# A change to a kernel

A Trainium2 kernel in raw Bass for eight cores. Each change is traced through the code before it is run; then its result is given, and at the end why.

## The inputs

From the reference program:

~~~python
kernel_name = 'mk_recurrent_d1_jaxref_1024_83c431'
def setup_inputs(seed: int = 0):
    np.random.seed(seed)
    _w = jnp.asarray
    def _L0_attn_setup():
        import jax, jax.numpy as jnp
        import numpy as np
        D_MODEL = 1024
        NHEAD = 16
        HEAD_DIM = D_MODEL // NHEAD
        WINDOW = 128
        BATCH = 2
        SEQ = 4096
        def _sliding_window_attention(q, k, v, window):
            B, H, S, D = q.shape
            W = window
            nc = S // W
            qc = q.reshape(B, H, nc, W, D)
            kb = k.reshape(B, H, nc, W, D)
            vb = v.reshape(B, H, nc, W, D)
            kprev = jnp.pad(kb, ((0, 0), (0, 0), (1, 0), (0, 0), (0, 0)))[:, :, :-1]
            vprev = jnp.pad(vb, ((0, 0), (0, 0), (1, 0), (0, 0), (0, 0)))[:, :, :-1]
            k2 = jnp.concatenate([kprev, kb], axis=3)
            v2 = jnp.concatenate([vprev, vb], axis=3)
            scores = jnp.einsum('bhcid,bhcjd->bhcij', qc, k2) / jnp.sqrt(jnp.asarray(D, dtype=q.dtype))
            i = jnp.arange(W)[:, None]
            j = jnp.arange(2 * W)[None, :]
            band = (j >= i + 1) & (j <= i + W)
            c = jnp.arange(nc)[:, None, None]
            valid = band[None] & ((c > 0) | (j[None] >= W))
            neg_inf = jnp.asarray(-jnp.inf, dtype=scores.dtype)
            scores = jnp.where(valid[None, None], scores, neg_inf)
            attn = jax.nn.softmax(scores, axis=-1)
            out = jnp.einsum('bhcij,bhcjd->bhcid', attn, v2)
            return out.reshape(B, H, S, D)
        key = jax.random.key(seed)
        kx, kq, kk, kv, ko = jax.random.split(key, 5)
        scale = 0.02
        return {'x': jax.random.normal(kx, (BATCH, SEQ, D_MODEL), dtype=jnp.float32), 'Wq': jax.random.normal(kq, (D_MODEL, D_MODEL), dtype=jnp.float32) * scale, 'Wk': jax.random.normal(kk, (D_MODEL, D_MODEL), dtype=jnp.float32) * scale, 'Wv': jax.random.normal(kv, (D_MODEL, D_MODEL), dtype=jnp.float32) * scale, 'Wo': jax.random.normal(ko, (D_MODEL, D_MODEL), dtype=jnp.float32) * scale}
    _L0_attn_in = _L0_attn_setup()
    def _L0_ffn_setup():
        import jax, jax.numpy as jnp
        import numpy as np
        INT8_MAX = 127.0
        def _absmax_scale(x, axes):
            amax = jnp.max(jnp.abs(x), axis=axes, keepdims=True)
            return jnp.maximum(amax, 1e-12) / INT8_MAX
        key = jax.random.key(seed)
        k1, k2 = jax.random.split(key)
        lhs = jax.random.normal(k1, (4, 8192, 1024), dtype=jnp.float32)
        rhs = jax.random.normal(k2, (1024, 1024), dtype=jnp.float32)
        return {'lhs': lhs, 'rhs': rhs}
    _L0_ffn_in = _L0_ffn_setup()
    _d = {
        "L0_attn_x": _L0_attn_in["x"],
        "L0_attn_Wq": _L0_attn_in["Wq"],
        "L0_attn_Wk": _L0_attn_in["Wk"],
        "L0_attn_Wv": _L0_attn_in["Wv"],
        "L0_attn_Wo": _L0_attn_in["Wo"],
        "L0_ffn_rhs": _L0_ffn_in["rhs"],
    }
    _x0 = _d["L0_attn_x"]
    _d["L0_attn_x"] = jax.random.normal(jax.random.fold_in(jax.random.key(seed), 1), (16, 2048, 1024), dtype=_x0.dtype)
    del _x0
    return _d
~~~

## The kernel

This version passes the check below. Parts that the changes do not touch are left out, as marked.

~~~python
import numpy as np
import ml_dtypes
import concourse.bass as bass
import concourse.mybir as mybir
from concourse.bass_utils import run_bass_kernel_spmd
from contextlib import ExitStack
F32 = mybir.dt.float32
BF16 = mybir.dt.bfloat16
AF = mybir.ActivationFunctionType
ALU = mybir.AluOpType
AX = mybir.AxisListType
MAGIC = 12582912.0
NC = 32
NSEQ = 16
D = 1024
VW = 16 * 65
XS, XR, QLR, VR, NSM = 4, 3, 6, 6, 6
MEAN, VAR, VE, Y0, YT, RSTD, AMAX, MX, LSH, REC, SQN, BNS = 0, 1, 2, 3, 4, 5, 6, 7, 8, 9, 10, 12
SMW = 24
C_MAGIC, C_NHALF, C_RST, C_RAM, C_RSC, C_RS = 144, 146, 148, 156, 164, 176
NPRE, NTL = 6, 4
class Tokens:
    def __init__(self, named=None):
        self.count = {}
        self.named = named if named is not None else {}
        self.emit = named is not None
    def add(self, sem, n, tag):
        c = self.count.get(sem, 0) + n
        self.count[sem] = c
        if tag is not None:
            self.named[(sem, tag)] = c
def halves(k, *idx):
    return [(k, i, h) for i in idx for h in range(2)]
def slot_gaps(c):
    s = c // 2
    x = [("KQ"[c % 2 == 0], s + 1, g) for g in range(4)]
    v, f, o = halves("V", c + 2), halves("F", c), halves("O", c - 1)
    if c < 2:
        v = halves("V", c + 4)
        return [v[:1], [], v[1:], []]
    if c == 2:
        o0 = halves("O", 0)
        return [x[:2], x[2:] + o0[:1], o0[1:] + o[:1], o[1:] + f]
    if c == 3:
        return [x[:2], x[2:], f[:1], f[1:] + o]
    if c == NC - 2:
        return [f[:1], f[1:], o[:1], o[1:]]
    if c == NC - 1:
        return [f[:1], f[1:], o[:1] + [("TA", c, 0)], o[1:] + [("TA", c, 1)]]
    return [x[:2], x[2:] + v[:1], v[1:] + f[:1], f[1:] + o]
def pe_order():
    one = lambda gs: [("G", [g], range(8)) for g in gs]
    ks = lambda k, s: [(k, s, g) for g in range(4)]
    out = one(halves("TX", 0, 1))
    out += [("G", ks("Q", 0), range(5))] + one(halves("TX", 2)) + [("G", ks("Q", 0), range(5, 7))]
    out += one(halves("TX", 3)) + [("G", ks("Q", 0), range(7, 8))]
    out += one(ks("Q", 1)) + one(halves("TL", 0, 1))
    out += [("G", ks("K", 0), range(8))] + one(halves("TL", 2))
    out += one(ks("K", 1)) + one(halves("TL", 3))
    for h in range(2):
        out += one(halves("TR", *range(4 * h, 4 * h + 4)) + [("RS", 0, h), ("F", 0, h), ("F", 1, h)])
    out += [("G", halves("V", 0, 1), range(8))]
    out += one(halves("TX", 4) + halves("V", 2) + halves("TX", 5) + halves("V", 3))
    for c in range(NC):
        for b, gap in enumerate(slot_gaps(c)):
            out.append(("S", c, b))
            if b:
                out.append(("A", c, b - 1))
            elif c:
                out.append(("A", c - 1, 3))
            out += one(gap)
    last = halves("O", NC - 1)
    out += [("A", NC - 1, 3)] + one([("TA", NC - 1, 2)])
    out += [("G", [g], range(6)) for g in last] + one([("TA", NC - 1, 3)])
    out += [("G", [g], range(6, 8)) for g in last]
    return out
def evacuator(g):
    k, i, h = g
    if k in ("TX", "TL", "TR"):
        return "av"[h == 0]
    return "v" if k in "FO" else "a"
def build():
    nc = bass.Bass("TRN2", target_bir_lowering=False)
    dram = lambda n, shp, dt, k="ExternalInput": nc.dram_tensor(n, shp, dt, kind=k).ap()
    x_h = dram("x", [NC * 128, D], F32)
# ... lines 86 to 89 left out
    y_h = dram("y", [NC * 128, D], F32, "ExternalOutput")
    order = pe_order()
    groups = list(dict.fromkeys(g for o in order if o[0] == "G" for g in o[1]))
    early = [g for g in groups if g[0] in ("TX", "TL", "TR", "RS")]
    bank, before = {}, {}
    for r, gs in enumerate(([g for g in groups if g not in early], early)):
        for i, g in enumerate(gs):
            bank[g] = 4 * r + i % 4
            if i >= 4:
                before[g] = gs[i - 4]
    with ExitStack() as es:
        sb = lambda n, cols, dt: es.enter_context(nc.sbuf_tensor(n, [128, cols], dt))
# ... lines 102 to 109 left out
        qt = [sb(f"qt{i}", 2048, BF16) for i in range(2)]
        kt = [sb(f"kt{i}", 2048, BF16) for i in range(2)]
        vv = [sb(f"vv{i}", VW, BF16) for i in range(VR)]
        ee = [sb(f"ee{i}", 1024, BF16) for i in range(4)]
        ao = [sb(f"ao{i}", 1024, BF16) for i in range(2)]
        aot = [sb(f"aot{i}", 1024, BF16) for i in range(2)]
# ... lines 116 to 122 left out
        sm = sb("sm", 192, F32)
        ps = lambda n, cols: es.enter_context(nc.psum_tensor(n, [128, cols], F32))
        pj = [ps(f"pj{i}", 512) for i in range(4)]
        psc = ps("psc", 1024)
        pav = [ps(f"pav{i}", 512) for i in range(2)]
        banks = [p[:] for p in pj + pav] + [psc[:, 0:512], psc[:, 512:1024]]
# ... lines 129 to 133 left out
        S = {n: es.enter_context(nc.semaphore("s_" + n)) for n in names}
# ... lines 135 to 137 left out
        def op(fn, sem=None, tag=None, n=1):
            if tok[0].emit:
                i = fn()
                if sem is not None:
                    i.then_inc(S[sem], n)
            if sem is not None:
                tok[0].add(sem, n, tag)
        def need(eng, sem, tag):
            if tok[0].emit:
                eng.wait_ge(S[sem], tok[0].named[(sem, tag)])
        def landed(eng, sem, nth):
            if tok[0].emit:
                eng.wait_ge(S[sem], 16 * (nth + 1))
        def own(eng, sem):
            if tok[0].emit:
                eng.wait_ge(S[sem], tok[0].count[sem])
        def col(c, k, n=1):
            b = (c % NSM) * SMW + k
            return sm[:, b:b + n]
        def view(t, off, *dims):
            return bass.AP(t, off, [[t.shape[1], 128]] + [list(d) for d in dims])
        stage = [gg[0], gg[1], zb, tb, xr[0], xr[1], xr[2], tb]
        rst_bf = [aot[0], aot[1], ao[0], ao[1]]
        def emptied(eng, g):
            need(eng, evacuator(g), ("ev",) + g)
        def load_x(sync, c):
            if c >= XS:
                need(sync, "v", ("ql", c - XS))
            op(lambda: sync.dma_start(xs[c % XS][:], x_h[c * 128:(c + 1) * 128, :]), f"lx{c % XS}", c, 16)
        def load_xr(sync, c):
# ... lines 168 to 179 left out
        def t_ql(sync, c):
            need(sync, "v", ("ql", c))
            if c >= QLR:
                need(sync, "t", ("F", c - QLR, 1))
            op(lambda: sync.dma_start_transpose(view(qlt[c % QLR], 0, (128, 8), (1, 128)),
                                                view(qlr[c % 2], 0, (128, 8), (1, 128))), f"tql{c % 2}", c, 16)
        def t_ao(sync, c):
            need(sync, "v", ("norm", c, 3))
            need(sync, "t", ("O", c - 2, 1) if c >= 2 else ("TR", 4 + c, 1))
            op(lambda: sync.dma_start_transpose(view(aot[c % 2], 0, (128, 8), (1, 128)),
                                                view(ao[c % 2], 0, (128, 8), (1, 128))), f"tao{c % 2}", c, 16)
        def store(sync, c):
            need(sync, "p", ("add", c, 1))
            op(lambda: sync.dma_start(y_h[c * 128:(c + 1) * 128, :], xr[c % XR][:]), f"st{c % XR}", c, 16)
        def store_last(sync):
            c = NC - 1
            for h, sem in enumerate((f"st{c % XR}", "stl")):
                need(sync, "pv"[h], ("add", c, h))
                op(lambda h=h: sync.dma_start(y_h[c * 128:(c + 1) * 128, h * 512:(h + 1) * 512],
                                              xr[c % XR][:, h * 512:(h + 1) * 512]), sem, c, 16)
        def load_rh(sync, i):
            if i == 7:
                need(sync, "p", ("rcast", 3))
            op(lambda: sync.dma_start(stage[i][:], rhst_h[i * 128:(i + 1) * 128, :]), f"rh{i % 7}", i, 16)
        def emit_sync(sync):
            for c in range(4):
                load_x(sync, c)
            landed(sync, "wk5", 0)
            for i in range(8):
                load_rh(sync, i)
            for c in range(4, 7):
                load_x(sync, c)
            for c in range(NC):
                if c:
                    t_ao(sync, c - 1)
                if 2 <= c < NC - 5:
                    load_x(sync, c + 5)
                if c:
                    load_xr(sync, c - 1)
                if c >= 2:
                    store(sync, c - 2)
                if 2 <= c < NC - 4:
                    t_xn(sync, c + 4)
                if c < NC - 4:
                    t_ql(sync, c + 4)
            load_xr(sync, NC - 1)
            store(sync, NC - 2)
            store_last(sync)
            for i in range(XR):
                landed(sync, f"st{i}", (NC - 1 - i) // XR)
            landed(sync, "stl", 0)
        def bn(v, c):
            landed(v, f"lx{c % XS}", c // XS)
            for h in range(2):
                op(lambda h=h: v.bn_stats(col(c, BNS + 6 * h, 6), xs[c % XS][:, h * 512:(h + 1) * 512]), "v")
            own(v, "v")
            op(lambda: v.bn_aggr(col(c, MEAN, 2), col(c, BNS, 12)), "v", ("bn", c))
        def ev_t(eng, g):
# ... lines 238 to 249 left out
            n = 256 if k == "TA" else 512
            src = banks[bank[g]][:, 0:n // 2].bitcast(BF16).rearrange("p (k t) -> p k t", t=128)
            if evacuator(g) == "v":
                op(lambda: eng.tensor_copy(dst, src), "v", ("ev",) + g)
            else:
                op(lambda: eng.copy(dst, src), "a", ("ev",) + g)
        def xn(v, c):
            need(v, "p", ("rstd", c))
            if 2 <= c < NPRE + 2:
                need(v, "t", ("TX", c - 2, 1))
            elif c >= 2:
                landed(v, f"txn{c % 2}", (c - 2 - NPRE) // 2)
            op(lambda: v.tensor_scalar(xnr[c % 2][:], xs[c % XS][:], col(c, MEAN), col(c, RSTD),
                                       ALU.subtract, ALU.mult), "v", ("xn", c))
        def amax(v, c):
            need(v, "a", ("cen", c))
            op(lambda: v.reduce_max(col(c, AMAX), xs[c % XS][:], AX.X, apply_absolute_value=True), "v")
            need(v, "p", ("rstd", c))
            own(v, "v")
            op(lambda: v.tensor_scalar(col(c, MX), col(c, AMAX), col(c, RSTD), 1e-12, ALU.mult, ALU.max), "v")
            own(v, "v")
            op(lambda: v.reciprocal(col(c, REC), col(c, MX)), "v")
            op(lambda: v.tensor_scalar_mul(col(c, LSH), col(c, MX), 0.5 / 127.0), "v", ("lsh", c))
            own(v, "v")
            op(lambda: v.tensor_scalar(col(c, SQN), col(c, REC), -127.0, col(c, RSTD), ALU.mult, ALU.mult),
               "v", ("sq", c))
        def ql(v, c):
            need(v, "a", ("qp", c))
            if 2 <= c < NTL + 2:
                need(v, "t", ("TL", c - 2, 1))
            elif c >= 2:
                landed(v, f"tql{c % 2}", (c - 2 - NTL) // 2)
            op(lambda: v.tensor_scalar(qlr[c % 2][:], xs[c % XS][:], -MAGIC, None, ALU.add), "v", ("ql", c))
# ... lines 283 to 294 left out
        def norm(v, c, b):
# ... lines 296 to 303 left out
            op(lambda: v.tensor_tensor(view(ao[c % 2], b * 256, (64, 4), (1, 64)), view(p, 0, (66, 4), (1, 64)),
                                       bass.AP(sm, C_RS + 4 * (b % 2), [[192, 128], [1, 4], [0, 64]]), ALU.mult),
               "v", ("norm", c, b))
        def zev(v, c, h):
            need(v, "t", ("F", c, h))
            if c == 0:
                emptied(v, ("RS", 0, h))
                need(v, "p", ("rcast", 3))
            else:
                need(v, "v", ("g", c - 1, h))
            op(lambda: v.scalar_tensor_tensor(zz[h], banks[bank["F", c, h]], col(c, LSH),
                                              rsb[:, h * 512:(h + 1) * 512], ALU.mult, ALU.mult),
               "v", ("ev", "F", c, h))
        def gate(v, c, h):
            need(v, "a", ("tanh", c, h))
            g = gg[c % 2][:, h * 512:(h + 1) * 512]
            op(lambda: v.scalar_tensor_tensor(g, g, 1.0, zz[h], ALU.add, ALU.mult), "v", ("g", c, h))
        def t1(v, c, h):
            need(v, "t", ("O", c, h))
            need(v, "v", ("g", c, h))
            need(v, "p", ("add", c - 1, h) if c else ("rcast", 7))
            op(lambda: v.tensor_tensor(tt[h], banks[bank["O", c, h]], gg[c % 2][:, h * 512:(h + 1) * 512],
                                       ALU.mult), "v", ("ev", "O", c, h))
        def add_last(v):
# ... lines 328 to 331 left out
            op(lambda: v.tensor_tensor(r, tt[1], r, ALU.add), "v", ("add", c, 1))
        def rabs(v, i):
            landed(v, f"rh{i % 7}", i // 7)
            op(lambda: v.reduce_max(sm[:, C_RAM + i:C_RAM + i + 1], stage[i][:], AX.X,
                                    apply_absolute_value=True), "v")
        def rscale(v, i):
            ram, rsc, rst = [sm[:, o + i:o + i + 2] for o in (C_RAM, C_RSC, C_RST)]
            own(v, "v")
            op(lambda: v.tensor_scalar(ram, ram, 1e-12, None, ALU.max), "v")
            own(v, "v")
            op(lambda: v.reciprocal(rsc, ram), "v")
            op(lambda: v.tensor_scalar_mul(rst, ram, 1.0 / 127.0), "v")
            own(v, "v")
            op(lambda: v.tensor_scalar_mul(rsc, rsc, 127.0), "v", ("rsc", i))
        def rdiag(v, h):
            need(v, "v", ("rsc", 4 * h + 2))
            if h == 0:
                landed(v, "li", 0)
            op(lambda: v.tensor_tensor(view(rsb, h * 512, (128, 4), (1, 128)), view(ident, 0, (0, 4), (1, 128)),
                                       bass.AP(sm, C_RST + 4 * h, [[192, 128], [1, 4], [0, 128]]), ALU.mult),
               "v", ("rdiag", h))
        def evac_v(v, g):
            k, i, h = g
            if k == "F":
                zev(v, i, h)
            elif k == "O":
                t1(v, i, h)
            elif evacuator(g) == "v":
                ev_t(v, g)
        def emit_vector(v):
            op(lambda: v.memset(sm[:, C_MAGIC:C_MAGIC + 1], MAGIC), "v")
            op(lambda: v.memset(sm[:, C_NHALF:C_NHALF + 1], -0.5), "v", ("const", 0))
            op(lambda: v.memset(ones[:], 1.0), "v", ("const", 1))
            for i in range(VR):
                op(lambda i=i: v.memset(view(vv[i], 64, (65, 16)), 1.0), "v", ("ones", i))
            bn(v, 0)
            bn(v, 1)
            xn(v, 0)
            xn(v, 1)
            evac_v(v, ("TX", 0, 0))
            evac_v(v, ("TX", 1, 0))
            bn(v, 2)
            bn(v, 3)
            xn(v, 2)
            xn(v, 3)
            amax(v, 0)
            evac_v(v, ("TX", 2, 0))
            evac_v(v, ("TX", 3, 0))
            ql(v, 0)
            amax(v, 1)
            ql(v, 1)
            amax(v, 2)
            evac_v(v, ("TL", 0, 0))
            ql(v, 2)
            amax(v, 3)
            evac_v(v, ("TL", 1, 0))
            ql(v, 3)
            evac_v(v, ("TL", 2, 0))
            rabs(v, 0)
            rabs(v, 1)
            rscale(v, 0)
            evac_v(v, ("TL", 3, 0))
            rabs(v, 2)
            rabs(v, 3)
            rscale(v, 2)
            rdiag(v, 0)
            evac_v(v, ("TR", 0, 0))
            evac_v(v, ("TR", 1, 0))
            rabs(v, 4)
            evac_v(v, ("TR", 2, 0))
            rabs(v, 5)
            rscale(v, 4)
            evac_v(v, ("TR", 3, 0))
            rabs(v, 6)
            zev(v, 0, 0)
            rabs(v, 7)
            rscale(v, 6)
            rdiag(v, 1)
            gate(v, 0, 0)
            zev(v, 1, 0)
            evac_v(v, ("TR", 4, 0))
            evac_v(v, ("TR", 5, 0))
            gate(v, 1, 0)
            evac_v(v, ("TR", 6, 0))
            evac_v(v, ("TR", 7, 0))
            bn(v, 4)
            zev(v, 0, 1)
            xn(v, 4)
            gate(v, 0, 1)
            zev(v, 1, 1)
            bn(v, 5)
            xn(v, 5)
            gate(v, 1, 1)
            evac_v(v, ("TX", 4, 0))
            evac_v(v, ("TX", 5, 0))
            extra = {(0, 1): [(amax, 4)], (0, 3): [(ql, 4)], (1, 1): [(amax, 5)], (1, 3): [(ql, 5)]}
            held, gates = None, []
            for c in range(NC):
                ln = 2 <= c < NC - 4
                for b, gap in enumerate(slot_gaps(c)):
                    if held:
                        evac_v(v, held)
                        if held[0] == "F":
                            gates.append(held[1:])
# ... lines 436 to 464 left out
            add_last(v)
        def cen(a, c):
            need(a, "v", ("bn", c))
            need(a, "v", ("xn", c))
            op(lambda: a.activation(xs[c % XS][:], xs[c % XS][:], AF.Identity, scale=-1.0, bias=col(c, MEAN)),
               "a", ("cen", c))
        def qp(a, c):
            need(a, "v", ("sq", c))
            op(lambda: a.activation(xs[c % XS][:], xs[c % XS][:], AF.Copy, scale=col(c, SQN), bias=MAGIC),
               "a", ("qp", c))
        def rq(a, i):
            need(a, "v", ("rsc", i - i % 2))
            st = stage[i]
            op(lambda: a.activation(st[:], st[:], AF.Copy, scale=sm[:, C_RSC + i:C_RSC + i + 1], bias=MAGIC),
               "a", ("rq", i))
        def ev_qk(a, k, s, g):
            need(a, "t", (k, s, g))
            dst = (qt if k == "Q" else kt)[s % 2]
            op(lambda: a.copy(dst[:, g * 512:(g + 1) * 512], banks[bank[k, s, g]]), "a", ("ev", k, s, g))
        def ev_v(a, c, h):
            need(a, "t", ("V", c, h))
            if h == 0 and c < VR:
                need(a, "v", ("ones", c))
            op(lambda: a.copy(view(vv[c % VR], h * 8 * 65, (65, 8), (1, 64)),
                              view(pj[bank["V", c, h]], 0, (64, 8), (1, 64))), "a", ("ev", "V", c, h))
        def ex(a, c, b):
            need(a, "t", ("S", c, b))
            if c:
                need(a, "t", ("A", c - 1, b))
            if c % NSEQ:
                o, i = ee[b][:], psc[:]
            else:
                o, i = view(ee[b], 128, (256, 4), (1, 128)), view(psc, 128, (256, 4), (1, 128))
            op(lambda: a.activation(o, i, AF.Exp, scale=0.125), "a", ("exp", c, b))
        def th(a, c, h):
            need(a, "v", ("ev", "F", c, h))
            if c >= 2:
                need(a, "v", ("ev", "O", c - 2, h))
            op(lambda: a.activation(gg[c % 2][:, h * 512:(h + 1) * 512], zz[h][:], AF.Tanh), "a", ("tanh", c, h))
        def evac_a(a, g):
            k, i, h = g
            if k in ("Q", "K"):
                ev_qk(a, *g)
            elif k == "V":
                ev_v(a, i, h)
            elif k == "RS":
                need(a, "t", g)
                op(lambda: a.copy(rsb[:, h * 512:(h + 1) * 512], banks[bank[g]]), "a", ("ev",) + g)
            elif evacuator(g) == "a":
                ev_t(a, g)
        def emit_scalar(a):
# ... lines 516 to 518 left out
            need(a, "v", ("const", 0))
            evac_a(a, ("TX", 0, 1))
            cen(a, 0)
            evac_a(a, ("TX", 1, 1))
            cen(a, 1)
            cen(a, 2)
            qp(a, 0)
            cen(a, 3)
            evac_a(a, ("TX", 2, 1))
            qp(a, 1)
            evac_a(a, ("TX", 3, 1))
            for g in range(4):
                ev_qk(a, "Q", 0, g)
            qp(a, 2)
            for g in range(4):
                ev_qk(a, "Q", 1, g)
            evac_a(a, ("TL", 0, 1))
            qp(a, 3)
            evac_a(a, ("TL", 1, 1))
            for g in range(4):
                ev_qk(a, "K", 0, g)
            evac_a(a, ("TL", 2, 1))
            for g in range(4):
                ev_qk(a, "K", 1, g)
            rq(a, 0)
            rq(a, 1)
            evac_a(a, ("TL", 3, 1))
            rq(a, 2)
            rq(a, 3)
            for i in range(3):
                evac_a(a, ("TR", i, 1))
            rq(a, 4)
            evac_a(a, ("TR", 3, 1))
            evac_a(a, ("RS", 0, 0))
            rq(a, 5)
            th(a, 0, 0)
            rq(a, 6)
            rq(a, 7)
            th(a, 1, 0)
            for i in range(4, 8):
                evac_a(a, ("TR", i, 1))
            evac_a(a, ("RS", 0, 1))
            th(a, 0, 1)
            cen(a, 4)
            th(a, 1, 1)
            cen(a, 5)
            for g in halves("V", 0, 1) + [("TX", 4, 1)] + halves("V", 2) + [("TX", 5, 1)]:
                evac_a(a, g)
            for g in halves("V", 3):
                evac_a(a, g)
            extra = {(0, 2): 4, (1, 2): 5}
            tanhs = []
            for c in range(NC):
                ln = 2 <= c < NC - 4
                for b, gap in enumerate(slot_gaps(c)):
                    ex(a, c, b)
                    for g in tanhs:
                        th(a, *g)
                    if ln and b == 1:
                        cen(a, c + 4)
                    if ln and b == 2:
                        qp(a, c + 4)
                    if (c, b) in extra:
                        qp(a, extra[c, b])
                    for g in gap:
                        evac_a(a, g)
                    tanhs = [g[1:] for g in gap if g[0] == "F"]
            for b in (2, 3):
                evac_a(a, ("TA", NC - 1, b))
        def group_steps(t, g):
            k, i, j = g
            p = banks[bank[g]]
            if k == "RS":
                yield [lambda: t.matmul(p, ones[:], rsb[:, j * 512:(j + 1) * 512], start=True, stop=True)]
            elif k[0] == "T":
                src = {"TX": xnr, "TL": qlr, "TA": ao}.get(k)
                src, n = (src[i % 2], 4 if k != "TA" else 2) if src else (rst_bf[i % 4], 4)
                o = p[:, 0:n * 64].bitcast(BF16)
                yield [(lambda m=m: t.transpose(o[:, m * 128:(m + 1) * 128],
                                                src[:, (j * n + m) * 128:(j * n + m + 1) * 128], ident[:]))
                       for m in range(n)]
            elif k in "QK":
                w = wq if k == "Q" else wk
                for kc in range(8):
                    yield [(lambda kc=kc, m=m: t.matmul(
                        p[:, m * 256:(m + 1) * 256],
                        w[:, kc * 1024 + (2 * j + m) * 128:kc * 1024 + (2 * j + m + 1) * 128],
                        xnt[i % 2][:, kc * 256:(kc + 1) * 256],
                        start=(kc == 0 and m == 0), stop=(kc == 7), skip_group_check=True)) for m in range(2)]
            else:
                src, off, step, w = {"V": (xnt[(i // 2) % 2], (i % 2) * 128, 256, wv), "F": (qlt[i % QLR], 0, 128, qrhs),
                                     "O": (aot[i % 2], 0, 128, wo)}[k]
                for kc in range(8):
                    yield [lambda kc=kc: t.matmul(p[:], src[:, off + kc * step:off + kc * step + 128],
                                                  w[:, kc * 1024 + j * 512:kc * 1024 + (j + 1) * 512],
                                                  start=(kc == 0), stop=(kc == 7))]
        def pe_ready(t, g):
            k, i, j = g
            if g in before:
                emptied(t, before[g])
            if k == "TX" and j == 0:
                if i == 0:
                    landed(t, "li", 0)
                need(t, "v", ("xn", i))
            if k == "TL" and j == 0:
                need(t, "v", ("ql", i))
            if k == "TR" and j == 0:
                need(t, "p", ("rcast", i))
            if k == "RS":
                need(t, "v", ("rdiag", j))
            if k == "TA":
                need(t, "v", ("norm", i, j))
            chunks = [2 * i, 2 * i + 1] if k in "QK" else [i] if k == "V" else []
            for c in chunks if j == 0 else []:
                if c < NPRE:
                    for h in range(2):
                        emptied(t, ("TX", c, h))
                else:
                    landed(t, f"txn{c % 2}", (c - NPRE) // 2)
            if k == "F":
                if j == 0 and i >= NTL:
                    landed(t, f"tql{i % 2}", (i - NTL) // 2)
                for h in range(2):
                    if j == 0 and i < NTL:
                        emptied(t, ("TL", i, h))
                    if i == 0:
                        emptied(t, ("TR", 4 * j + 3, h))
            if k == "O" and j == 0:
                if i == NC - 1:
                    emptied(t, ("TA", i, 2))
                else:
                    landed(t, f"tao{i % 2}", i // 2)
                if i == 0:
                    for kc in range(8):
                        landed(t, f"wo{kc}", 0)
        def pe_groups(t, gs, ks):
            for g in gs:
                if ks[0] == 0:
                    pe_ready(t, g)
                elif g == ("O", NC - 1, 0):
                    emptied(t, ("TA", NC - 1, 3))
            steps = [list(group_steps(t, g)) for g in gs]
            first = gs[0] in (("Q", 0, 0), ("K", 0, 0), ("V", 0, 0))
            for kc in ks:
                if first:
                    landed(t, f"w{gs[0][0].lower()}{kc}", 0)
                for g, st in zip(gs, steps):
                    if kc >= len(st):
                        continue
                    for n, f in enumerate(st[kc]):
                        last = kc == len(st) - 1 and n == len(st[kc]) - 1
                        op(f, "t" if last else None, g)
        def pe_scores(t, c, b):
            if b:
                need(t, "a", ("exp", c, b - 1))
            elif c:
                need(t, "a", ("exp", c - 1, 3))
            else:
                for g in early[-4:]:
                    emptied(t, g)
            if b == 0 and c % 2 == 0:
                for k in "QK":
                    need(t, "a", ("ev", k, c // 2, 3))
            s, o = c // 2, (c % 2) * 128
            todo = []
            for m in (2 * b, 2 * b + 1):
                for part in range(2):
                    if part == 0 and c % NSEQ == 0:
                        continue
                    kk, ko = (kt[s % 2], o) if part else ((kt[s % 2], 0) if c % 2 else (kt[(s + 1) % 2], 128))
# ... lines 689 to 696 left out
        def pe_av(t, c, b):
            need(t, "v", ("mask", c, b))
            if b >= 2:
                need(t, "v", ("norm", c, b - 2))
            elif c:
                need(t, "v", ("norm", c - 1, b + 2))
            if b == 0:
                need(t, "a", ("ev", "V", c, 1))
            e, p = ee[b], pav[b % 2]
            todo = []
            for n in range(4):
                h = 4 * b + n
                e0 = (h % 2) * 512 + (n // 2) * 256
                vc = vv[c % VR][:, h * 65:h * 65 + 65]
                vp = vv[(c - 1) % VR][:, h * 65:h * 65 + 65]
                out = p[:, n * 66:n * 66 + 65]
                both = c % NSEQ != 0
                if both:
                    todo.append(lambda out=out, e0=e0, vp=vp: t.matmul(out, e[:, e0:e0 + 128], vp,
                                                                      start=True, stop=False))
                todo.append(lambda out=out, e0=e0, vc=vc, both=both: t.matmul(
                    out, e[:, e0 + 128:e0 + 256], vc, start=not both, stop=True))
            for n, f in enumerate(todo):
                op(f, "t" if n == len(todo) - 1 else None, ("A", c, b))
        def emit_tensor(t):
            for o in order:
                if o[0] == "G":
                    pe_groups(t, o[1], o[2])
                elif o[0] == "S":
                    pe_scores(t, o[1], o[2])
                else:
                    pe_av(t, o[1], o[2])
        def rstd(p, c):
            need(p, "v", ("bn", c))
            if c == 0:
                need(p, "v", ("const", 0))
            nh = sm[:, C_NHALF:C_NHALF + 1]
            op(lambda: p.tensor_scalar(col(c, VE), col(c, VAR), 1e-5, 1.0, ALU.add, ALU.mult), "p")
            own(p, "p")
            op(lambda: p.tensor_tensor(col(c, Y0), col(c, VE), nh, ALU.pow), "p")
            own(p, "p")
            op(lambda: p.tensor_tensor(col(c, YT), col(c, Y0), col(c, VE), ALU.mult), "p")
            own(p, "p")
            op(lambda: p.tensor_tensor(col(c, YT), col(c, YT), col(c, Y0), ALU.mult), "p")
            own(p, "p")
            op(lambda: p.tensor_scalar(col(c, YT), col(c, YT), -0.5, 1.5, ALU.mult, ALU.add), "p")
            own(p, "p")
            op(lambda: p.tensor_tensor(col(c, RSTD), col(c, YT), col(c, Y0), ALU.mult), "p", ("rstd", c))
        def add(p, c, h):
            need(p, "v", ("ev", "O", c, h))
            if h == 0:
                landed(p, f"lr{c % XR}", c // XR)
            r = xr[c % XR][:, h * 512:(h + 1) * 512]
            op(lambda: p.tensor_tensor(r, tt[h], r, ALU.add), "p", ("add", c, h))
        def rcast(p, i):
            need(p, "a", ("rq", i))
            if i >= 4:
                need(p, "t", ("TR", i - 4, 1))
            op(lambda: p.tensor_scalar(rst_bf[i % 4][:], stage[i][:], -MAGIC, 1.0, ALU.add, ALU.mult),
               "p", ("rcast", i))
        def load_w(p, w, rows):
            t, src = (wq, wk, wv, wo)[w], w_hs[w]
            for kc in rows:
                op(lambda kc=kc: p.dma_start(t[:, kc * 1024:(kc + 1) * 1024], src[kc * 128:(kc + 1) * 128, :]),
                   f"w{'qkvo'[w]}{kc}", 0, 16)
        def emit_gpsimd(p):
            load_w(p, 0, range(4))
            rstd(p, 0)
            rstd(p, 1)
            load_w(p, 0, range(4, 8))
            load_w(p, 1, range(3))
            rstd(p, 2)
            rstd(p, 3)
            load_w(p, 1, range(3, 8))
            rcast(p, 0)
            rcast(p, 1)
            load_w(p, 2, range(4))
            rcast(p, 2)
            rcast(p, 3)
            load_w(p, 2, range(4, 8))
            for i in range(4, 8):
                rcast(p, i)
            rstd(p, 4)
            rstd(p, 5)
            load_w(p, 3, range(8))
            held = None
            for c in range(2, NC):
                for b, gap in enumerate(slot_gaps(c)):
                    todo = [held] if held else []
                    held = None
                    for g in gap:
                        if g[0] == "O":
                            todo.append(g)
                    if b == 3 and gap[-1] == todo[-1]:
                        held = todo.pop()
                    if b == 0 and c < NC - 4:
                        for g in todo:
                            add(p, *g[1:])
                        rstd(p, c + 4)
                        todo = []
                    for g in todo:
                        add(p, *g[1:])
            if held:
                add(p, *held[1:])
            add(p, NC - 1, 0)
# ... lines 802 to 806 left out
        def _(sync):
            emit_sync(sync)
        @block.vector
        def _(vector):
            emit_vector(vector)
        @block.scalar
        def _(scalar):
            emit_scalar(scalar)
        @block.tensor
        def _(tensor):
            emit_tensor(tensor)
        @block.gpsimd
        def _(gpsimd):
            emit_gpsimd(gpsimd)
    return nc
_NC_CACHE = [None]
# ... lines 823 to 841 left out
~~~

## The check

Each version is built for the chip and then run in the instruction-level simulator with its race detector on. The run must end, and the outputs must be finite and agree with the reference within bounds. A version can fail by a data race, a semaphore race, a deadlock, NaN or inf, wrong values, a read of memory that it has not written, or a refusal by the build. The simulator fills memory that was never written with NaN and refuses most reads of bytes that still belong to an earlier tile. The race detector takes semaphore waits and drains, with what follows from them, as order. Queue order serves between TensorE's matmuls and transposes, except in the row-tile case below; on another engine it does not order a compute instruction's write after an earlier compute instruction's read, whatever the distance. It also counts as data races, when nothing orders them, two engines on one PSUM bank and 32-partition quadrant, reads included; two matmuls from different row tiles of one tiling mode into one bank and quadrant; and two Pool instructions in which different Q7 cores both read or both write the same 16 partitions, the cores being counted from each operand's start partition. A wait on an engine's compute instruction covers its earlier compute instructions. Most reads of SBUF or PSUM bytes last written under another tensor's name are refused, padding included.

## Change 1, to the kernel above

~~~diff
--- before.py
+++ after.py
@@ -35,9 +35,11 @@
     s = c // 2
     x = [("KQ"[c % 2 == 0], s + 1, g) for g in range(4)]
     v, f, o = halves("V", c + 2), halves("F", c), halves("O", c - 1)
-    if c < 2:
-        v = halves("V", c + 4)
-        return [v[:1], [], v[1:], []]
+    if c == 0:
+        return [halves("TX", 4, 5), halves("V", 4)[:1], halves("V", 4)[1:], []]
+    if c == 1:
+        v, f1 = halves("V", 5), [("F", i, 1) for i in range(2)]
+        return [halves("TR", 4, 5), v[:1] + halves("TR", 6, 7), v[1:] + [("RS", 0, 1)] + f1[:1], f1[1:]]
     if c == 2:
         o0 = halves("O", 0)
         return [x[:2], x[2:] + o0[:1], o0[1:] + o[:1], o[1:] + f]
@@ -51,16 +53,16 @@
 def pe_order():
     one = lambda gs: [("G", [g], range(8)) for g in gs]
     ks = lambda k, s: [(k, s, g) for g in range(4)]
-    out = one(halves("TX", 0, 1))
-    out += [("G", ks("Q", 0), range(5))] + one(halves("TX", 2)) + [("G", ks("Q", 0), range(5, 7))]
-    out += one(halves("TX", 3)) + [("G", ks("Q", 0), range(7, 8))]
-    out += one(ks("Q", 1)) + one(halves("TL", 0, 1))
-    out += [("G", ks("K", 0), range(8))] + one(halves("TL", 2))
-    out += one(ks("K", 1)) + one(halves("TL", 3))
-    for h in range(2):
-        out += one(halves("TR", *range(4 * h, 4 * h + 4)) + [("RS", 0, h), ("F", 0, h), ("F", 1, h)])
-    out += [("G", halves("V", 0, 1), range(8))]
-    out += one(halves("TX", 4) + halves("V", 2) + halves("TX", 5) + halves("V", 3))
+    q0, q1, k0, k1 = ks("Q", 0), ks("Q", 1), ks("K", 0), ks("K", 1)
+    v0, v1 = halves("V", 0, 1), halves("V", 2, 3)
+    each = lambda gs, steps: [("G", [g], steps) for g in gs]
+    out = one(halves("TX", 0, 1)) + [("G", q0, range(4))] + one(halves("TX", 2)) + [("G", q0, range(4, 5))]
+    out += one(halves("TX", 3)) + [("G", q1, range(5)), ("G", q0, range(5, 6)), ("G", q1, range(5, 6))]
+    out += each(q0 + q1, range(6, 8))
+    out += [("G", k0, range(4)), ("G", k1, range(4))] + each(k0 + k1, range(4, 8))
+    out += one(halves("TL", 0, 1))
+    out += [("G", v0, range(4)), ("G", v1, range(4))] + each(v0 + v1, range(4, 8))
+    out += one(halves("TL", 2, 3) + halves("TR", 0, 1, 2, 3) + [("RS", 0, 0), ("F", 0, 0), ("F", 1, 0)])
     for c in range(NC):
         for b, gap in enumerate(slot_gaps(c)):
             out.append(("S", c, b))
@@ -78,6 +80,8 @@
     k, i, h = g
     if k in ("TX", "TL", "TR"):
         return "av"[h == 0]
+    if k in ("Q", "K"):
+        return "av"[i == 1]
     return "v" if k in "FO" else "a"
 def build():
     nc = bass.Bass("TRN2", target_bir_lowering=False)
@@ -90,7 +94,8 @@
     y_h = dram("y", [NC * 128, D], F32, "ExternalOutput")
     order = pe_order()
     groups = list(dict.fromkeys(g for o in order if o[0] == "G" for g in o[1]))
-    early = [g for g in groups if g[0] in ("TX", "TL", "TR", "RS")]
+    early = halves("TX", 2, 3) + [("Q", 1, g) for g in range(4)] + [("K", 1, g) for g in range(4)]
+    early += halves("V", 2, 3) + halves("TL", 2, 3) + halves("TR", 0, 1, 2, 3) + [("RS", 0, 0)]
     bank, before = {}, {}
     for r, gs in enumerate(([g for g in groups if g not in early], early)):
         for i, g in enumerate(gs):
@@ -204,11 +209,16 @@
         def emit_sync(sync):
             for c in range(4):
                 load_x(sync, c)
-            landed(sync, "wk5", 0)
-            for i in range(8):
+            landed(sync, "wk4", 0)
+            for i in range(4):
                 load_rh(sync, i)
-            for c in range(4, 7):
-                load_x(sync, c)
+            landed(sync, "wv2", 0)
+            load_x(sync, 4)
+            load_x(sync, 5)
+            landed(sync, "wv6", 0)
+            for i in range(4, 8):
+                load_rh(sync, i)
+            load_x(sync, 6)
             for c in range(NC):
                 if c:
                     t_ao(sync, c - 1)
@@ -254,7 +264,7 @@
             else:
                 op(lambda: eng.copy(dst, src), "a", ("ev",) + g)
         def xn(v, c):
-            need(v, "p", ("rstd", c))
+            need(v, "p", ("rstd", c if c >= NPRE else c - c % 2))
             if 2 <= c < NPRE + 2:
                 need(v, "t", ("TX", c - 2, 1))
             elif c >= 2:
@@ -264,7 +274,7 @@
         def amax(v, c):
             need(v, "a", ("cen", c))
             op(lambda: v.reduce_max(col(c, AMAX), xs[c % XS][:], AX.X, apply_absolute_value=True), "v")
-            need(v, "p", ("rstd", c))
+            need(v, "p", ("rstd", c if c >= NPRE else c - c % 2))
             own(v, "v")
             op(lambda: v.tensor_scalar(col(c, MX), col(c, AMAX), col(c, RSTD), 1e-12, ALU.mult, ALU.max), "v")
             own(v, "v")
@@ -352,7 +362,11 @@
                "v", ("rdiag", h))
         def evac_v(v, g):
             k, i, h = g
-            if k == "F":
+            if k in ("Q", "K"):
+                need(v, "t", g)
+                dst = (qt if k == "Q" else kt)[i % 2]
+                op(lambda: v.tensor_copy(dst[:, h * 512:(h + 1) * 512], banks[bank[g]]), "v", ("ev",) + g)
+            elif k == "F":
                 zev(v, i, h)
             elif k == "O":
                 t1(v, i, h)
@@ -366,65 +380,57 @@
                 op(lambda i=i: v.memset(view(vv[i], 64, (65, 16)), 1.0), "v", ("ones", i))
             bn(v, 0)
             bn(v, 1)
+            bn(v, 2)
             xn(v, 0)
             xn(v, 1)
             evac_v(v, ("TX", 0, 0))
+            bn(v, 3)
             evac_v(v, ("TX", 1, 0))
-            bn(v, 2)
-            bn(v, 3)
+            amax(v, 0)
             xn(v, 2)
             xn(v, 3)
-            amax(v, 0)
             evac_v(v, ("TX", 2, 0))
-            evac_v(v, ("TX", 3, 0))
             ql(v, 0)
             amax(v, 1)
+            evac_v(v, ("TX", 3, 0))
             ql(v, 1)
             amax(v, 2)
-            evac_v(v, ("TL", 0, 0))
-            ql(v, 2)
             amax(v, 3)
-            evac_v(v, ("TL", 1, 0))
-            ql(v, 3)
-            evac_v(v, ("TL", 2, 0))
+            for g in range(4):
+                evac_v(v, ("Q", 1, g))
             rabs(v, 0)
             rabs(v, 1)
             rscale(v, 0)
-            evac_v(v, ("TL", 3, 0))
+            evac_v(v, ("K", 1, 0))
+            evac_v(v, ("K", 1, 1))
             rabs(v, 2)
+            evac_v(v, ("K", 1, 2))
+            evac_v(v, ("K", 1, 3))
+            evac_v(v, ("TL", 0, 0))
+            evac_v(v, ("TL", 1, 0))
+            ql(v, 2)
+            ql(v, 3)
             rabs(v, 3)
             rscale(v, 2)
             rdiag(v, 0)
-            evac_v(v, ("TR", 0, 0))
-            evac_v(v, ("TR", 1, 0))
+            bn(v, 4)
+            bn(v, 5)
+            evac_v(v, ("TL", 2, 0))
+            evac_v(v, ("TL", 3, 0))
+            for i in range(4):
+                evac_v(v, ("TR", i, 0))
+            xn(v, 4)
+            xn(v, 5)
             rabs(v, 4)
-            evac_v(v, ("TR", 2, 0))
+            zev(v, 0, 0)
             rabs(v, 5)
             rscale(v, 4)
-            evac_v(v, ("TR", 3, 0))
-            rabs(v, 6)
-            zev(v, 0, 0)
-            rabs(v, 7)
-            rscale(v, 6)
-            rdiag(v, 1)
             gate(v, 0, 0)
             zev(v, 1, 0)
-            evac_v(v, ("TR", 4, 0))
-            evac_v(v, ("TR", 5, 0))
+            rabs(v, 6)
             gate(v, 1, 0)
-            evac_v(v, ("TR", 6, 0))
-            evac_v(v, ("TR", 7, 0))
-            bn(v, 4)
-            zev(v, 0, 1)
-            xn(v, 4)
-            gate(v, 0, 1)
-            zev(v, 1, 1)
-            bn(v, 5)
-            xn(v, 5)
-            gate(v, 1, 1)
-            evac_v(v, ("TX", 4, 0))
-            evac_v(v, ("TX", 5, 0))
-            extra = {(0, 1): [(amax, 4)], (0, 3): [(ql, 4)], (1, 1): [(amax, 5)], (1, 3): [(ql, 5)]}
+            extra = {(0, 1): [(rabs, 7), (rscale, 6)], (0, 2): [(rdiag, 1)], (0, 3): [(amax, 4)], (1, 1): [(ql, 4)],
+                     (1, 2): [(amax, 5)], (2, 0): [(ql, 5)]}
             held, gates = None, []
             for c in range(NC):
                 ln = 2 <= c < NC - 4
@@ -486,7 +492,7 @@
             if h == 0 and c < VR:
                 need(a, "v", ("ones", c))
             op(lambda: a.copy(view(vv[c % VR], h * 8 * 65, (65, 8), (1, 64)),
-                              view(pj[bank["V", c, h]], 0, (64, 8), (1, 64))), "a", ("ev", "V", c, h))
+                              banks[bank["V", c, h]].rearrange("p (n d) -> p n d", d=64)), "a", ("ev", "V", c, h))
         def ex(a, c, b):
             need(a, "t", ("S", c, b))
             if c:
@@ -521,52 +527,35 @@
             cen(a, 0)
             evac_a(a, ("TX", 1, 1))
             cen(a, 1)
+            qp(a, 0)
+            evac_a(a, ("TX", 2, 1))
             cen(a, 2)
-            qp(a, 0)
+            evac_a(a, ("TX", 3, 1))
             cen(a, 3)
-            evac_a(a, ("TX", 2, 1))
             qp(a, 1)
-            evac_a(a, ("TX", 3, 1))
             for g in range(4):
                 ev_qk(a, "Q", 0, g)
             qp(a, 2)
-            for g in range(4):
-                ev_qk(a, "Q", 1, g)
-            evac_a(a, ("TL", 0, 1))
             qp(a, 3)
-            evac_a(a, ("TL", 1, 1))
             for g in range(4):
                 ev_qk(a, "K", 0, g)
-            evac_a(a, ("TL", 2, 1))
-            for g in range(4):
-                ev_qk(a, "K", 1, g)
             rq(a, 0)
             rq(a, 1)
-            evac_a(a, ("TL", 3, 1))
+            evac_a(a, ("TL", 0, 1))
+            evac_a(a, ("TL", 1, 1))
             rq(a, 2)
             rq(a, 3)
-            for i in range(3):
-                evac_a(a, ("TR", i, 1))
+            for g in halves("V", 0, 1, 2, 3):
+                evac_a(a, g)
+            for g in halves("TL", 2, 3) + halves("TR", 0, 1, 2, 3) + [("RS", 0, 0)]:
+                evac_a(a, g)
+            cen(a, 4)
+            cen(a, 5)
             rq(a, 4)
-            evac_a(a, ("TR", 3, 1))
-            evac_a(a, ("RS", 0, 0))
+            th(a, 0, 0)
             rq(a, 5)
-            th(a, 0, 0)
-            rq(a, 6)
-            rq(a, 7)
             th(a, 1, 0)
-            for i in range(4, 8):
-                evac_a(a, ("TR", i, 1))
-            evac_a(a, ("RS", 0, 1))
-            th(a, 0, 1)
-            cen(a, 4)
-            th(a, 1, 1)
-            cen(a, 5)
-            for g in halves("V", 0, 1) + [("TX", 4, 1)] + halves("V", 2) + [("TX", 5, 1)]:
-                evac_a(a, g)
-            for g in halves("V", 3):
-                evac_a(a, g)
-            extra = {(0, 2): 4, (1, 2): 5}
+            extra = {(0, 1): [(rq, 6)], (0, 2): [(rq, 7)], (1, 0): [(qp, 4)], (1, 3): [(qp, 5)]}
             tanhs = []
             for c in range(NC):
                 ln = 2 <= c < NC - 4
@@ -578,8 +567,8 @@
                         cen(a, c + 4)
                     if ln and b == 2:
                         qp(a, c + 4)
-                    if (c, b) in extra:
-                        qp(a, extra[c, b])
+                    for f, i in extra.get((c, b), []):
+                        f(a, i)
                     for g in gap:
                         evac_a(a, g)
                     tanhs = [g[1:] for g in gap if g[0] == "F"]
@@ -652,19 +641,19 @@
                     for kc in range(8):
                         landed(t, f"wo{kc}", 0)
         def pe_groups(t, gs, ks):
-            for g in gs:
-                if ks[0] == 0:
-                    pe_ready(t, g)
-                elif g == ("O", NC - 1, 0):
-                    emptied(t, ("TA", NC - 1, 3))
+            w = gs[0][0].lower()
+            arriving = gs[0][1] < (4 if w == "v" else 2) and w in "qkv"
             steps = [list(group_steps(t, g)) for g in gs]
-            first = gs[0] in (("Q", 0, 0), ("K", 0, 0), ("V", 0, 0))
             for kc in ks:
-                if first:
-                    landed(t, f"w{gs[0][0].lower()}{kc}", 0)
+                if arriving:
+                    landed(t, f"w{w}{kc}", 0)
                 for g, st in zip(gs, steps):
                     if kc >= len(st):
                         continue
+                    if kc == 0:
+                        pe_ready(t, g)
+                    elif kc == 6 and g == ("O", NC - 1, 0):
+                        emptied(t, ("TA", NC - 1, 3))
                     for n, f in enumerate(st[kc]):
                         last = kc == len(st) - 1 and n == len(st[kc]) - 1
                         op(f, "t" if last else None, g)
@@ -678,7 +667,7 @@
                     emptied(t, g)
             if b == 0 and c % 2 == 0:
                 for k in "QK":
-                    need(t, "a", ("ev", k, c // 2, 3))
+                    emptied(t, (k, c // 2, 3))
             s, o = c // 2, (c % 2) * 128
             todo = []
             for m in (2 * b, 2 * b + 1):
@@ -727,21 +716,23 @@
                 else:
                     pe_av(t, o[1], o[2])
         def rstd(p, c):
-            need(p, "v", ("bn", c))
+            n = 2 if c < NPRE else 1
+            need(p, "v", ("bn", c + n - 1))
             if c == 0:
                 need(p, "v", ("const", 0))
-            nh = sm[:, C_NHALF:C_NHALF + 1]
-            op(lambda: p.tensor_scalar(col(c, VE), col(c, VAR), 1e-5, 1.0, ALU.add, ALU.mult), "p")
+            f = lambda k: bass.AP(sm, (c % NSM) * SMW + k, [[192, 128], [SMW, n]])
+            nh = bass.AP(sm, C_NHALF, [[192, 128], [0, n]])
+            op(lambda: p.tensor_scalar(f(VE), f(VAR), 1e-5, 1.0, ALU.add, ALU.mult), "p")
             own(p, "p")
-            op(lambda: p.tensor_tensor(col(c, Y0), col(c, VE), nh, ALU.pow), "p")
+            op(lambda: p.tensor_tensor(f(Y0), f(VE), nh, ALU.pow), "p")
             own(p, "p")
-            op(lambda: p.tensor_tensor(col(c, YT), col(c, Y0), col(c, VE), ALU.mult), "p")
+            op(lambda: p.tensor_tensor(f(YT), f(Y0), f(VE), ALU.mult), "p")
             own(p, "p")
-            op(lambda: p.tensor_tensor(col(c, YT), col(c, YT), col(c, Y0), ALU.mult), "p")
+            op(lambda: p.tensor_tensor(f(YT), f(YT), f(Y0), ALU.mult), "p")
             own(p, "p")
-            op(lambda: p.tensor_scalar(col(c, YT), col(c, YT), -0.5, 1.5, ALU.mult, ALU.add), "p")
+            op(lambda: p.tensor_scalar(f(YT), f(YT), -0.5, 1.5, ALU.mult, ALU.add), "p")
             own(p, "p")
-            op(lambda: p.tensor_tensor(col(c, RSTD), col(c, YT), col(c, Y0), ALU.mult), "p", ("rstd", c))
+            op(lambda: p.tensor_tensor(f(RSTD), f(YT), f(Y0), ALU.mult), "p", ("rstd", c))
         def add(p, c, h):
             need(p, "v", ("ev", "O", c, h))
             if h == 0:
@@ -760,25 +751,25 @@
                 op(lambda kc=kc: p.dma_start(t[:, kc * 1024:(kc + 1) * 1024], src[kc * 128:(kc + 1) * 128, :]),
                    f"w{'qkvo'[w]}{kc}", 0, 16)
         def emit_gpsimd(p):
-            load_w(p, 0, range(4))
+            load_w(p, 0, range(2))
+            need(p, "v", ("bn", 0))
+            load_w(p, 0, range(2, 4))
             rstd(p, 0)
-            rstd(p, 1)
             load_w(p, 0, range(4, 8))
-            load_w(p, 1, range(3))
             rstd(p, 2)
-            rstd(p, 3)
-            load_w(p, 1, range(3, 8))
+            load_w(p, 1, range(8))
+            landed(p, "rh1", 0)
+            load_w(p, 2, range(4))
             rcast(p, 0)
             rcast(p, 1)
-            load_w(p, 2, range(4))
+            load_w(p, 2, range(4, 8))
             rcast(p, 2)
             rcast(p, 3)
-            load_w(p, 2, range(4, 8))
+            rstd(p, 4)
+            landed(p, "rh6", 0)
+            load_w(p, 3, range(8))
             for i in range(4, 8):
                 rcast(p, i)
-            rstd(p, 4)
-            rstd(p, 5)
-            load_w(p, 3, range(8))
             held = None
             for c in range(2, NC):
                 for b, gap in enumerate(slot_gaps(c)):
~~~

### Trace

1. Hunks in order.
- `slot_gaps`: slots of c=0 and c=1 now hold TX4-5, V4, TR4-7, V5, RS(0,1), F(0,1), F(1,1).
- `pe_order`: Q0/Q1, K0/K1, V0/V1 interleaved; of the TR, RS and F groups only TR0-3, RS(0,0), F(0,0), F(1,0) stay ahead of the loop.
- `evacuator`: Q1 and K1 go to "v".
- `early`: a written list over banks 4 to 7.
- `emit_sync`: waits on wk4, wv2, wv6; the rh loads are split.
- `xn`, `amax`: wait for the even rstd token below NPRE.
- `evac_v`: copies Q/K. `emit_vector`: new order and `extra`.
- `ev_v`: reads `banks[...]` rearranged. `emit_scalar`: new order and `extra`.
- `pe_groups`: readiness moves inside the step loop; weight waits are repeated. `pe_scores`: `emptied`.
- `rstd`: two chunks at once. `emit_gpsimd`: new load order.

2. Banks. The early list has 4+4+4+4+4+8+1 = 29 groups: TX2-3, Q1, K1, V2-3, TL2-3 each fill banks 4,5,6,7; TR0-1 take 4 to 7, TR2-3 again, RS(0,0) takes 4. `early[-4:]` is TR(2,1) in 5, TR(3,0) in 6, TR(3,1) in 7, RS in 4. Does this cover psc and pav before the first scores? Yes, each of the four banks' last user is waited for. The others: TX0-1, Q0, K0, TL0-1, V0-1 in 0 to 3, F(0,0) in 0, F(1,0) in 1, TX4 in 2,3, TX5 in 0,1, V4 in 2,3, TR4 in 0,1, TR5 in 2,3, V5(0) in 0, TR6 in 1,2, TR7 in 3,0, V5(1) in 1, RS(0,1) in 2, F(0,1) in 3, F(1,1) in 0. Each first step runs `pe_ready`, which waits for `before[g]`. Q0 and Q1 are open together, but in different banks, so no `first_mm` clears another group's bits.

3. `ev_v` had `pj[bank]`, which could not serve V2-3 in banks 4 to 7. `banks[...]` is 512 columns, so "(n d)" with d=64 gives 8 by 64, matching the destination. This closes at its own line.

4. `rstd` pairs. c=0,2,4 address slots (0,1), (2,3), (4,5), step SMW=24, within the 144 columns before C_MAGIC. `need(p, "v", ("bn", c + n - 1))` covers both inputs. For xn(3) the token is rstd 2, whose last op writes RSTD for both. For c at 6 and above n is 1. The zero-step constant operand is a read. No fault here.

5. Load cycle. Pool waits rh1 after issuing all wk; sync issues rh1 after wk4. Sync waits wv2, issued on Pool right after rh1. Sync waits wv6, issued after rcast(0) and rcast(1), which need rq, rsc(0), rabs 0 and 1, all of loaded rows. Pool's `landed(p, "rh6", 0)` needs load_rh(6), and that stands before load_rh(7), whose wait is rcast 3, already issued ahead on Pool. load_x(4) and load_x(5) wait for ql 0 and 1. No cycle appears.

6. `evac_v` takes every Q/K group it is handed, without asking `evacuator`. If the loop hands it all of a gap, Q(2,g) would be copied by Vector and Scalar both. The call in the loop lies in the omitted lines of emit_vector, so this stays open and carries no weight alone.

7. Staging buffers. Do the moved TR groups still read intact bytes? `rst_bf = [aot[0], aot[1], ao[0], ao[1]]`, so rcast(4) to rcast(7) write aot[0], aot[1], ao[0], ao[1], and TR(6) reads ao[0], TR(7) reads ao[1]. Before the change all TR groups, and so all rcasts, came ahead of S(0,0). Now TensorE runs: S(0,0), TX4, TX5; S(0,1), A(0,0), V(4,0); S(0,2), A(0,1), V(4,1); S(0,3), A(0,2); S(1,0), A(0,3), TR4, TR5; S(1,1), A(1,0), V(5,0), TR6, TR7.

8. The other user of ao[0] is `view(ao[c % 2], b * 256, (64, 4), (1, 64))` in norm(0,b), 256 columns per b. A(0,2) waits `need(v_sem, ("norm", c, b - 2))`, in the code `need(t, "v", ("norm", c, b - 2))`, so norm(0,0) has written ao[0] columns 0 to 255 before A(0,2), and A(0,3) has waited for norm(0,1), columns 256 to 511. TR(6) comes after both. The transposed rhs rows of block 6 and the attention output of chunk 0 therefore occupy the same bytes at the same time.

9. Is Pool's rcast(6) ordered with norm(0,b)? Its waits are rq(6) and TR(2,1). rq(6) is issued by Scalar in extra (0,1) after ex(0,1), and needs rsc(6), which Vector makes in extra (0,1). Nothing printed makes Vector wait for rcast(6) before norm(0,1) to norm(0,3): zev(0,h) waits only for rcast 3, and A(0,b) waits for mask, norm and V tokens. The first printed Vector wait that covers rcast 6 is t1(0,h) with `("rcast", 7)`, after O(0), far later. In the other direction rcast(6) waits only for a Vector token around slot (0,1). So Pool writes all 1024 columns of ao[0] while Vector writes the quarters of norm(0,1) to norm(0,3), unordered.

10. ao[1]. norm(1,0) writes it once A(1,0) is done. TR(7) is issued after A(1,0) and reads ao[1]. A wait on A(1,0) does not cover TR(7), so this is a read against a later write with no order, unless an omitted wait exists. aot[0] and aot[1] are safe: t_ao waits for TR(4,1) and TR(5,1).

11. Could omitted lines save it? The opening lines of norm are left out. Suppose they waited for TR(6,1) at c=0: norm(0,0) would wait for an instruction behind A(0,2) on the TensorE queue, and A(0,2) waits for norm(0,0). That is a deadlock. A wait for rcast(6) alone, in norm(0,1) to norm(0,3), would still overwrite columns of TR(6)'s source. No form of wait leaves both data intact. The old order needed no such wait: a wait on A(0,b) already covered TR4-7, which stood earlier in the same queue.

12. Remaining places. gg, zb and tb as stages: zev(0) waits rcast 3, which covers stages 0 to 3, and t1 waits rcast 7. rsb half 1: zev(0,1) waits for RS(0,1) emptied. The F(0,1), F(1,1) gates come before O(0) in c=2. These hold by printed waits.

13. Weighing. The overlap of ao[0]/ao[1] with rhs blocks 6 and 7 is certain. It surfaces first as unordered writes of rcast(6) and norm(0,b), or TR(7) against norm(1,0). Wrong values would follow were the detector silent; a deadlock is the form if the hidden lines of norm wait for TR. The forecast is a data race.

Verdict before the run: it fails with a data race (chance of passing: 4 in 100).

### Result

The version failed with a data race.

~~~text
RaceCondition: Single-core race (core 0)
WRITE(ao0) without proper synchronization with prior op WRITE(ao0) which is Pool instruction #61, but this WRITE is only synchronized with Pool instructions through #50.
Prior Instruction I-10812 :  PL TensorScalarPtr out=[dt.bfloat16@ao0_set:[[1024, 128], [1, 1024]]] in=[dt.float32@xr2_set:[[1024, 128], [1, 1024]], -12582912, 1] op0=AluOpType.add reverse0=False op1=AluOpType.mult reverse1=False apply_transpose=False is_tensor_scalar_addr=False is_scalar_tensor_tensor=False is_tensor_tensor_scan=False negate_second_output=False  update:S[s_p]++1
Current Instruction I-754 : DVE TensorTensor out=[dt.bfloat16@ao0_set+256:[[1024, 128], [1, 256]]] in=[dt.float32@pav1_set:[[512, 128], [66, 4], [1, 64]], dt.float32@sm_set+180:[[192, 128], [1, 4], [0, 64]]] op=AluOpType.mult  update:S[s_v]++1
~~~

## Trying a fix

Steps 8 and 9 found it: Pool #61, reading xr2, is rcast(6); the DVE write at ao0+256 is norm(0,1), synchronized only through Pool #50. Step 10 adds ao[1]. Blocks 6 and 7 need other bytes: qlt[4] and qlt[5], unused until t_ql(4) and t_ql(5), which must await TR6 and TR7.

~~~diff
--- before.py
+++ after.py
@@ -163,5 +163,5 @@
             return bass.AP(t, off, [[t.shape[1], 128]] + [list(d) for d in dims])
         stage = [gg[0], gg[1], zb, tb, xr[0], xr[1], xr[2], tb]
-        rst_bf = [aot[0], aot[1], ao[0], ao[1]]
+        rst_bf = [aot[0], aot[1], ao[0], ao[1], aot[0], aot[1], qlt[4], qlt[5]]
         def emptied(eng, g):
             need(eng, evacuator(g), ("ev",) + g)
@@ -187,4 +187,6 @@
             if c >= QLR:
                 need(sync, "t", ("F", c - QLR, 1))
+            else:
+                need(sync, "t", ("TR", c + 2, 1))
             op(lambda: sync.dma_start_transpose(view(qlt[c % QLR], 0, (128, 8), (1, 128)),
                                                 view(qlr[c % 2], 0, (128, 8), (1, 128))), f"tql{c % 2}", c, 16)
@@ -582,5 +584,5 @@
             elif k[0] == "T":
                 src = {"TX": xnr, "TL": qlr, "TA": ao}.get(k)
-                src, n = (src[i % 2], 4 if k != "TA" else 2) if src else (rst_bf[i % 4], 4)
+                src, n = (src[i % 2], 4 if k != "TA" else 2) if src else (rst_bf[i], 4)
                 o = p[:, 0:n * 64].bitcast(BF16)
                 yield [(lambda m=m: t.transpose(o[:, m * 128:(m + 1) * 128],
@@ -744,5 +746,5 @@
             if i >= 4:
                 need(p, "t", ("TR", i - 4, 1))
-            op(lambda: p.tensor_scalar(rst_bf[i % 4][:], stage[i][:], -MAGIC, 1.0, ALU.add, ALU.mult),
+            op(lambda: p.tensor_scalar(rst_bf[i][:], stage[i][:], -MAGIC, 1.0, ALU.add, ALU.mult),
                "p", ("rcast", i))
         def load_w(p, w, rows):
~~~

The late casts no longer share ao with norm, and the transposes into qlt[4] and qlt[5] start after TR6 and TR7 have read them. No memory is added. TR6 and TR7 need nothing queued behind t_ql(4) on sync, so the new waits close no cycle. The remaining risk is a fault the first one hid: the left-out Vector loop may hand evac_v the Scalar Q/K groups, or place gate(0,1) too late for zev(1,1). Chance of passing: 77 in 100.

The patched version passed the check.

The pass confirms that the shared `ao` bytes were the fault. The patch cures it; no chip ran the patched version. It holds `t_ql(4)` for TR6 and `t_ql(5)` for TR7, and also `t_ao(0)` queued behind the first. The new staging relied on left-out lines for `qlt`'s allocation and `ev_t`'s target. For i of 6 and 7, `need(p, "t", ("TR", i - 4, 1))` now guards no reuse. No hunk was tested alone.

## Why change 1 failed

Vector must be ordered with Pool's write to the same bytes; that rule is the message's. Formerly TR4 to TR7 preceded S(0,0), so a wait on A(0,b) covered them and their casts.

A chip could be harmed (not run): TR6 could transpose attention output, or a late cast could wipe that output before `t_ao(0)` reads it. The overview page of the Trainium skill calls unsynchronised concurrent access a real hazard.

The trace in hindsight. The forecast of the trace was right. Steps 7 to 9 decided it.

Step 9 is false in "The first printed Vector wait that covers rcast 6 is t1(0,h)". `zev(0,1)` waits for F(0,1) in slot (1,2). That stands behind TR6 on TensorE, and TR6 waited for `rcast(6)`. This is still too late for chunk 0's `norm`.

Step 11's "No form of wait leaves both data intact" is unproven. It tested waits in `norm` only, not `rcast(6)` waiting for `tao0` (not run; Vector's order is partly left out).

Step 10's overlap on `ao[1]` is gone from the patched version. The doubt of step 6, and the gate order of step 12, rested on left-out lines. The pass clears both, as the patch leaves `evac_v` and the gates alone.

To carry over. When groups move later in a TensorE queue, list every buffer their sources borrow. For each, check that whichever owner comes second still writes only after the other's writes and last read, since a wait on a later queue entry may have been the only protection.
